# A change to a kernel

A Trainium2 kernel in raw Bass. Each change is traced through the code before it is run; then its result is given, and at the end why.

## The inputs

From the reference program:

~~~python
kernel_name = 'mk_perceiver_d2_seqx_r8_123c5b'
~~~

The reference program's inputs, by name, type and shape:

~~~text
x: float32 [64, 64, 128]
ctx_768: float32 [64, 128, 96]
mask_BxS2_bk0: bool [64, 128]
L0_xattn_ln_x_g: float32 [96]
L0_xattn_ln_x_b: float32 [96]
L0_xattn_ln_l_g: float32 [128]
L0_xattn_ln_l_b: float32 [128]
L0_xattn_qn_g: float32 [64]
L0_xattn_kn_g: float32 [64]
L0_xattn_Wq: float32 [128, 128]
L0_xattn_Wkv: float32 [256, 96]
L0_xattn_Wlkv: float32 [256, 128]
L0_xattn_Wo: float32 [128, 128]
L0_xattn_bo: float32 [128]
L0_attn_W_qkv: float32 [384, 128]
L0_ffn_ln_g: float32 [128]
L0_ffn_ln_b: float32 [128]
L0_ffn_bn_g: float32 [128]
L0_ffn_bn_b: float32 [128]
L0_ffn_bn_mean: float32 [128]
L0_ffn_bn_var: float32 [128]
L0_ffn_Wr: float32 [128, 8]
L0_ffn_br: float32 [8]
L0_ffn_W_down: float32 [8, 128, 64]
L0_ffn_b_down: float32 [8, 64]
L0_ffn_W_up: float32 [8, 64, 128]
L0_ffn_b_up: float32 [8, 128]
L1_xattn_Wq: float32 [128, 128]
L1_xattn_bq: float32 [128]
L1_xattn_Wk: float32 [96, 128]
L1_xattn_bk: float32 [128]
L1_xattn_Wv: float32 [96, 128]
L1_xattn_bv: float32 [128]
L1_xattn_Wo: float32 [128, 128]
L1_xattn_bo: float32 [128]
L1_attn_global_token: float32 [1, 1, 128]
L1_attn_qkv_w: float32 [384, 128]
L1_attn_proj_w: float32 [128, 128]
L1_attn_proj_b: float32 [128]
L1_ffn_router_w: float32 [8, 128]
L1_ffn_gate_w: float32 [8, 128, 256]
L1_ffn_gate_b: float32 [8, 256]
L1_ffn_up_w: float32 [8, 128, 256]
L1_ffn_up_b: float32 [8, 256]
L1_ffn_down_w: float32 [8, 256, 128]
L1_ffn_down_b: float32 [8, 128]
~~~

## The kernel

This version passes the check below. Parts that the changes do not touch are left out, as marked.

~~~python
from contextlib import ExitStack
import concourse.bass as bass
from concourse import mybir
ALU = mybir.AluOpType
ACT = mybir.ActivationFunctionType
F32 = mybir.dt.float32
BF16 = mybir.dt.bfloat16
U8 = mybir.dt.uint8
AX_X = mybir.AxisListType.X
P = 128
B, S, C = 64, 64, 128
TILES = B * S // P
M, CC = 128, 96
G = 4
GW = G * P
GROUPS = TILES // G
EPS = 1e-5
RMS_EPS = 1e-8
NEG = -1e30
HD0 = 64
NK0 = M + S
HP, HD = 8, 8
# ... lines 23 to 26 left out
E = 8
H0 = 64
CH0 = E * H0 // P
FC = 2
PAIR_TURNS = TILES // 2
GROUP_TURNS = GROUPS // 2
LNX_G, LNX_B, LNL_G, LNL_B, QN_G, KN_G, FLN_G, FLN_B, BN_G, BN_B, BN_M, BN_V, BQ4, BK4, GTOK = range(15)
BDOWN = 15
GATE_B = BDOWN + CH0
UP_B = GATE_B + E * FC
BV4H = UP_B + E * FC
NCOLS = BV4H + 2
BO0, BO4, BO5 = range(3)
def perceiver_kernel(nc, x, ctx, ctxT, mask, cols, rows, br, iota8, ident, headmask, sel2, qneg, e64, esel,
                     w_kv0, w_qkv0, w_o0, w_qkv1, w_r2, w_down2, w_up2, b_up2,
                     w_q4, w_k4, w_v4, w_o4, w_qkv5, w_o5, w_r6, w_gate6, w_up6, w_down6, b_down6, out):
    with ExitStack() as stack:
        def sb(name, shape, dt=F32):
            return stack.enter_context(nc.sbuf_tensor(name, shape, dt))
        def sem(name):
            return stack.enter_context(nc.semaphore(name))
        def two(name):
            return [sem(f"{name}_{s}") for s in range(2)]
        bank = [[stack.enter_context(nc.psum_tensor(f"bank{s}{i}", [P, 512], F32)) for i in range(2)] for s in range(2)]
        wide = [stack.enter_context(nc.psum_tensor(f"wide{s}", [P, 2, 512], F32)) for s in range(2)]
        x_sb = sb("x_sb", [P, TILES * C])
        ctx_sb = sb("ctx_sb", [P, B * CC])
        feat_T = sb("feat_T", [P, TILES * P])
        stats = sb("stats", [P, TILES * 6])
# ... lines 56 to 65 left out
        neg_half = sb("neg_half", [P, B])
        cols_sb = sb("cols_sb", [P, NCOLS])
        rows_sb = sb("rows_sb", [P, 3, C])
# ... lines 69 to 72 left out
        sel2_sb = sb("sel2_sb", [2, P], BF16)
# ... lines 74 to 77 left out
        mneg = sb("mneg", [2, TILES * M], BF16)
        wkv0 = sb("wkv0", [CC, 2 * C])
        wqkv0 = sb("wqkv0", [P, 3 * C])
        wo0 = sb("wo0", [P, C])
# ... lines 82 to 97 left out
        gq0 = sb("gq0", [P, 1])
        bq4s = sb("bq4s", [P, 1])
        def col(i):
            return cols_sb[:, i:i + 1]
        def pairs(name, shape, dt=F32):
            return [sb(f"{name}{s}", shape, dt) for s in range(2)]
        xn = pairs("xn", [P, G, C])
        xT = pairs("xT", [P, GW])
        xb = pairs("xb", [P, C])
# ... lines 107 to 109 left out
        sm = pairs("sm", [P, 64])
# ... lines 111 to 128 left out
        LOADED = 16 * len(loads)
        loaded_later = sem("loaded_later")
        LATER = 16 * len(later)
        lnT = [xT[s][:, 0:P] for s in range(2)]
        cnT = [xT[s][:, P:3 * P] for s in range(2)]
        qT0 = [xT[s][:, 3 * P:4 * P] for s in range(2)]
        flat = [[t[s][:, :, :].rearrange("p a b -> p (a b)") for s in range(2)] for t in (probs, probsT)]
        bigf = [big[s][:, :, :, :].rearrange("p a b c -> p (a b c)") for s in range(2)]
        p0 = [flat[0][s][:, 0:2 * NK0].rearrange("p (h k) -> p h k", h=2) for s in range(2)]
        kT0 = [flat[0][s][:, 512:896] for s in range(2)]
        oT0 = [flat[0][s][:, 896:1024] for s in range(2)]
        pT0 = [flat[1][s][:, 0:512] for s in range(2)]
        vc = [flat[1][s][:, 512:768] for s in range(2)]
        vl = [flat[1][s][:, 768:1024] for s in range(2)]
        qk0 = [bigf[s][:, 0:512] for s in range(2)]
        sq = [bigf[s][:, 512:1024] for s in range(2)]
        bq = [flat[0][s][:, 0:512] for s in range(2)]
        bk = [flat[0][s][:, 512:1024] for s in range(2)]
        bv = [flat[1][s][:, 0:512] for s in range(2)]
        bpT = [flat[1][s][:, 512:1024] for s in range(2)]
# ... lines 149 to 172 left out
        mst = pairs("mst", [2, M], BF16)
# ... lines 174 to 181 left out
        sg = [flat[0][0][:, 0:512], flat[0][0][:, 512:1024]]
        hf = [flat[0][1][:, 0:512], flat[0][1][:, 512:1024]]
        yacc = xn[0]
        a_normed, a_turned, a_lnT, a_proj, a_sq = sem("a_normed"), sem("a_turned"), sem("a_lnT"), sem("a_proj"), sem("a_sq")
        a_ss, a_ssm, a_rk, a_qkn, a_qkT = sem("a_ss"), sem("a_ssm"), sem("a_rk"), sem("a_qkn"), sem("a_qkT")
        a_qTs, a_scores, a_nmx, a_exp = sem("a_qTs"), sem("a_scores"), sem("a_nmx"), sem("a_exp")
        a_rden, a_pn, a_pT, a_pTs = sem("a_rden"), sem("a_pn"), sem("a_pT"), sem("a_pTs")
        a_oT, a_oTs, a_y, a_xb, a_upd = sem("a_oT"), sem("a_oTs"), sem("a_y"), sem("a_xb"), sem("a_upd")
# ... lines 190 to 214 left out
        KX = S + 1
        def xt(tile, n=1):
            return x_sb[:, bass.ds(tile * C, n * C)]
        def spread(ap, n):
            return ap.unsqueeze(len(ap.shape)).to_broadcast(list(ap.shape) + [n])
        def live(c):
            return 0 <= c < B
        def live_tile(i):
            return 0 <= i < TILES
        def run_slots(eng, k, slot):
            first = k * (B // 4)
            for c in range(-3, 6):
                slot(first, c)
            with eng.Fori(first, first + 13) as t:
                for c in range(6, 10):
                    slot(t, c)
            for c in range(6 + 13 * 4, B + 6):
                slot(first, c)
        @block.sync
        def _(sp):
            for dst, src in loads:
                sp.dma_start(dst, src).then_inc(loaded, 16)
            for dst, src in later:
                sp.dma_start(dst, src).then_inc(loaded_later, 16)
            for s in range(2):
                sp.dma_start(ctxT_s[s][:, :], ctxT[:, s * 2 * M:(s + 1) * 2 * M]).then_inc(d_ctx[s], 16)
            with sp.Fori(1, PAIR_TURNS) as t:
                for s in range(2):
                    sp.wait_ge(d_vp, 2 * t + s - 1)
                    sp.dma_start(ctxT_s[s][:, :], ctxT[:, bass.ds((2 * t + s) * 2 * M, 2 * M)]).then_inc(d_ctx[s], 16)
            with sp.Fori(0, GROUPS) as g:
                sp.wait_ge(f_upd, g + 1)
                sp.dma_start(out[:, bass.ds(g * G, G), :],
                             xt(g * G, G).rearrange("p (t c) -> p t c", c=C)).then_inc(stored, 16)
            sp.wait_ge(stored, 16 * GROUPS)
        @block.gpsimd
        def _(pool):
            nc.gpsimd.memset(neg_half[:, :], -0.5).then_inc(consts, 1)
            pool.wait_ge(consts, 1)
            def power(n, dst, width):
                pool.wait_ge(stat_var, n)
                nc.gpsimd.tensor_tensor(dst, st_v[:, 0:width], neg_half[:, 0:width], ALU.pow).then_inc(stat_rstd, 1)
            pool.wait_ge(loaded_later, LATER)
            power(1, rstd[:, :], TILES)
            power(2, crstd[:, :], B)
            with pool.Fori(0, PAIR_TURNS) as t:
                for s in range(2):
                    tile = 2 * t + s
                    pool.wait_ge(a_normed, 2 * t + s + 1)
                    nc.gpsimd.tensor_tensor(xb[s][:, :], xt(tile), rows_sb[:, BO0, :], ALU.add).then_inc(a_xb, 1)
                for s in range(2):
                    pool.wait_ge(a_ssm, 2 * t + s + 1)
                    nc.gpsimd.tensor_tensor(sm[s][:, 16:24], sm[s][:, 8:16], neg_half[:, 0:8],
                                            ALU.pow).then_inc(a_rk, 1)
            power(3, rstd[:, :], TILES)
            for s in range(2):
                nc.gpsimd.memset(pbd[s], 0.0).then_inc(b_zero, 1)
            power(4, rstd[:, :], TILES)
            pool.wait_ge(c_route, 1)
            nc.gpsimd.tensor_tensor(rt[:, 1:2], rt[:, 0:1], neg_half[:, 0:1], ALU.pow).then_inc(c_exp, 1)
            pool.wait_ge(c_spread_s, 1)
            with pool.Fori(0, GROUP_TURNS) as t:
                for s in range(2):
                    g = 2 * t + s
                    pool.wait_ge(c_h, 2 * CH0 * t + s + 1)
                    nc.gpsimd.tensor_copy(ctok[s].rearrange("p (b q) -> p b q", q=S),
                                          spread(coefT[:, bass.ds(g * 2 * G, 2 * G)], S)).then_inc(c_tok, 1)
            for k, bo, n in ((0, BO4, 5), (1, BO5, 6)):
                power(n, rstd[:, :], TILES)
                if k == 0:
                    for s in range(2):
                        nc.gpsimd.memset(vaug[s][:, :, :, 16:17], 1.0).then_inc(d_ones, 1)
                        nc.gpsimd.memset(on4[s][:, HP * HD:P], 0.0).then_inc(d_ones, 1)
                def pool_slot(t, c):
                    u, b, here = 4 * t + c, c % 2, 2 * t + c // 2
                    par = (c // 2 + 1) % 2
                    if b == 0 and live(c - 6):
                        pool.wait_ge(d_ys, 2 * t + (c - 6) // 2 + 1)
                        pool.wait_ge(d_xb, 2 * t + (c - 6) // 2 + 1)
                        tile = 2 * t + (c - 6) // 2 - k * TILES
                        nc.gpsimd.tensor_tensor(xt(tile), xt(tile), ysb[(c - 6) // 2 % 2][:, :], ALU.add).then_inc(d_upd, 1)
                    if live_tile(c // 2 + 1):
                        pool.wait_ge(d_qk, 2 * here + 3)
                        if live(c - 2):
                            pool.wait_ge(d_scores, u - 1)
                        nc.gpsimd.tensor_tensor(
                            big[par][:, b, :, :],
                            xT[par][:, 256 + b * S:256 + (b + 1) * S].unsqueeze(1).to_broadcast([P, 2 * HP, S]),
                            spread(hm_sb[:, :], S), ALU.mult).then_inc(d_qm, 1)
                    if b == 1 and live_tile(c // 2 + 2):
                        pool.wait_ge(d_normed, here + 3)
                        tile = here + 2 - k * TILES
                        nc.gpsimd.tensor_tensor(xt(tile), xt(tile), rows_sb[:, bo, :], ALU.add).then_inc(d_xb, 1)
                run_slots(pool, k, pool_slot)
            power(7, rstd[:, :], TILES)
        @block.scalar
        def _(act):
            ID, SQ, EXP = ACT.Identity, ACT.Square, ACT.Exp
            act.wait_ge(loaded, LOADED)
            act.wait_ge(loaded_later, LATER)
            act.wait_ge(vec, 2)
            with act.Fori(0, PAIR_TURNS) as t:
                for s in range(2):
                    T = bank[s][0]
                    act.wait_ge(a_turned, 2 * t + s + 1)
                    nc.scalar.activation(lnT[s], T[:, 0:P], ID, bias=col(LNL_B), scale=col(LNL_G))
                    nc.scalar.activation(cnT[s][0:CC, :], T[0:CC, P:3 * P], ID, bias=cols_sb[0:CC, LNX_B:LNX_B + 1],
                                         scale=cols_sb[0:CC, LNX_G:LNX_G + 1]).then_inc(a_lnT, 1)
                for s in range(2):
                    act.wait_ge(a_proj, 2 * t + s + 1)
                    nc.scalar.activation(sq[s][:, 0:256], wide[s][:, 1, 0:256], SQ)
                    nc.scalar.activation(sq[s][:, 256:512].rearrange("p (b k) -> p b k", b=2),
                                         wide[s][:, 0, :].rearrange("p (b k) -> p b k", b=2)[:, :, 0:P],
                                         SQ).then_inc(a_sq, 1)
                for s in range(2):
                    act.wait_ge(a_qkT, 2 * t + s + 1)
                    nc.scalar.activation(qT0[s], bank[s][0][:, 0:P], ID, scale=gq0[:, 0:1])
                    nc.scalar.activation(kT0[s], bank[s][0][:, P:4 * P], ID).then_inc(a_qTs, 1)
                for s in range(2):
                    act.wait_ge(a_nmx, 2 * t + s + 1)
                    for h in range(2):
                        ins = nc.scalar.activation(p0[s][:, h, :], (bank[s][1], wide[s][:, 0, :])[h][:, 0:NK0], EXP,
                                                   bias=sm[s][:, 24 + h:25 + h], scale=1.0,
                                                   accum_out=sm[s][:, 26 + h:27 + h])
                    ins.then_inc(a_exp, 1)
                for s in range(2):
                    act.wait_ge(a_pT, 2 * t + s + 1)
                    nc.scalar.activation(pT0[s][:, 0:2 * P], bank[s][0][:, 0:2 * P], ID)
                    nc.scalar.activation(pT0[s][0:S, 2 * P:4 * P], bank[s][0][0:S, 2 * P:4 * P], ID).then_inc(a_pTs, 1)
                for s in range(2):
                    act.wait_ge(a_oT, 2 * t + s + 1)
                    nc.scalar.activation(oT0[s], wide[s][:, 0, 0:P], ID).then_inc(a_oTs, 1)
            act.wait_ge(b_zero, 2)
            with act.Fori(0, GROUP_TURNS) as t:
                for s in range(2):
                    act.wait_ge(b_turned, 2 * t + s + 1)
                    nc.scalar.activation(xT[s][:, :], bank[s][0][:, :], ID).then_inc(b_xT, 1)
                for s in range(2):
                    act.wait_ge(b_qk, 2 * t + s + 1)
                    nc.scalar.activation(bq[s], wide[s][:, 0, :], ID, scale=SC1).then_inc(b_q, 1)
                for s in range(2):
                    act.wait_ge(b_sub, 2 * t + s + 1)
# ... lines 357 to 361 left out
                for s in range(2):
                    act.wait_ge(b_pT, 2 * t + s + 1)
                    nc.scalar.activation(bpT[s], wide[s][:, 1, :], ID).then_inc(b_pTs, 1)
            with act.Fori(0, GROUP_TURNS) as t:
                for s in range(2):
                    act.wait_ge(c_turned, 2 * t + s + 1)
                    nc.scalar.activation(feat_T[:, bass.ds((2 * t + s) * GW, GW)], bank[s][0][:, :], ID,
                                         bias=col(FLN_B), scale=col(FLN_G)).then_inc(c_z, 1)
            act.wait_ge(c_route, 2)
            nc.scalar.activation(ex[:, :], lg2[:, :], EXP, accum_out=rt64[:, 2:3]).then_inc(c_exp, 1)
            with act.Fori(0, GROUP_TURNS) as t:
                for c in range(CH0):
# ... lines 374 to 446 left out
        def _(dve):
            SUB, MUL, ADD, MAX = ALU.subtract, ALU.mult, ALU.add, ALU.max
            v = nc.vector
            done = [0]
            def link(ins):
                done[0] += 1
                ins.then_inc(vec, 1)
                dve.wait_ge(vec, done[0])
            def variance(src, mean_dst, n, a, b):
                link(v.tensor_tensor(st_a[:, 0:n], src[:, :, 1], src[:, :, 4], ADD))
                link(v.tensor_scalar(mean_dst, st_a[:, 0:n], 0.5, None, MUL))
                link(v.tensor_tensor(st_b[:, 0:n], src[:, :, 1], src[:, :, 4], SUB))
                link(v.tensor_tensor(st_c[:, 0:n], src[:, :, 2], src[:, :, 5], ADD))
                link(v.scalar_tensor_tensor(st_d[:, 0:n], st_b[:, 0:n], 0.25, st_b[:, 0:n], MUL, MUL))
                width = C if n == TILES else CC
                link(v.scalar_tensor_tensor(st_a[:, 0:n], st_c[:, 0:n], 1.0 / width, st_d[:, 0:n], MUL, ADD))
                done[0] += 1
                v.tensor_scalar(st_v[:, 0:n], st_a[:, 0:n], a, b, MUL, ADD).then_inc(vec, 1)
                dve.wait_ge(vec, done[0])
                v.tensor_scalar(st_a[:, 0:1], st_v[:, 0:1], 1.0, None, MUL).then_inc(stat_var, 1)
            TWICE = (1.0 + EPS, EPS * EPS)
            ONCE = (1.0, EPS)
            def normalise(dst, tile, n, normed):
                for j in range(n):
                    ins = v.tensor_scalar(dst[:, j, :], xt(tile + j), mean[:, bass.ds(tile + j, 1)],
                                          rstd[:, bass.ds(tile + j, 1)], SUB, MUL)
                ins.then_inc(normed, 1)
# ... lines 474 to 476 left out
            done[0] += 1
            v.scalar_tensor_tensor(gq0[:, :], col(QN_G), SC0, col(KN_G), MUL, MUL).then_inc(vec, 1)
            dve.wait_ge(vec, done[0])
            v.tensor_scalar(bq4s[:, :], col(BQ4), SC4, None, MUL).then_inc(d_bq, 1)
            for s in range(2):
                v.tensor_copy(xg[s][:, :, 0:1], spread(col(GTOK), 2).rearrange("p a b -> p b a")).then_inc(d_gtok, 1)
            for i in range(TILES):
                link(v.bn_stats(st[:, i, :], xt(i)))
# ... lines 485 to 487 left out
            dve.wait_ge(stat_rstd, 1)
            variance(cst, cmean[:, :], B, *ONCE)
            dve.wait_ge(stat_rstd, 2)
            with dve.Fori(0, PAIR_TURNS) as t:
                for s in range(2):
                    tile = 2 * t + s
                    for b in range(2):
                        v.tensor_scalar(xn[s][:, 1 + b, 0:CC], ctx_sb[:, bass.ds((2 * tile + b) * CC, CC)],
                                        cmean[:, bass.ds(2 * tile + b, 1)], crstd[:, bass.ds(2 * tile + b, 1)], SUB, MUL)
                    v.tensor_copy(mst[s][:, :], mneg[:, bass.ds(tile * M, M)])
                    normalise(xn[s], tile, 1, a_normed)
                for s in range(2):
                    dve.wait_ge(a_sq, 2 * t + s + 1)
                    v.tensor_reduce(sm[s][:, 0:8], sq[s].rearrange("p (h d) -> p h d", d=HD0), AX_X, ADD).then_inc(a_ss, 1)
                for s in range(2):
                    kv, ql = wide[s][:, 0, :].rearrange("p (b k) -> p b k", b=2), wide[s][:, 1, :]
                    v.tensor_copy(vc[s].rearrange("p (b k) -> p b k", b=2), kv[:, :, P:2 * P])
                    v.tensor_copy(vl[s][0:S, :], ql[0:S, 256:512])
                for s in range(2):
                    dve.wait_ge(a_ss, 2 * t + s + 1)
                    v.tensor_scalar(sm[s][:, 8:16], sm[s][:, 0:8], 1.0 / HD0, RMS_EPS * RMS_EPS, MUL, MAX).then_inc(a_ssm, 1)
                for s in range(2):
                    kv, ql = wide[s][:, 0, :].rearrange("p (b k) -> p b k", b=2), wide[s][:, 1, :]
                    dve.wait_ge(a_rk, 2 * t + s + 1)
                    v.tensor_tensor(qk0[s][:, 0:256].rearrange("p (h d) -> p h d", d=HD0),
                                    ql[:, 0:256].rearrange("p (h d) -> p h d", d=HD0),
                                    spread(sm[s][:, 16:20], HD0), MUL)
                    for b in range(2):
                        ins = v.tensor_tensor(qk0[s][:, 256 + b * P:256 + (b + 1) * P].rearrange("p (h d) -> p h d", d=HD0),
                                              kv[:, b, 0:P].rearrange("p (h d) -> p h d", d=HD0),
                                              spread(sm[s][:, 20 + 2 * b:22 + 2 * b], HD0), MUL)
                    ins.then_inc(a_qkn, 1)
                for s in range(2):
                    dve.wait_ge(a_scores, 2 * t + s + 1)
                    v.tensor_reduce(sm[s][:, 24:25], bank[s][1][:, 0:NK0], AX_X, MAX, negate=True)
                    v.tensor_reduce(sm[s][:, 25:26], wide[s][:, 0, 0:NK0], AX_X, MAX, negate=True).then_inc(a_nmx, 1)
                for s in range(2):
                    dve.wait_ge(a_exp, 2 * t + s + 1)
                    v.reciprocal(sm[s][:, 28:30], sm[s][:, 26:28]).then_inc(a_rden, 1)
                for s in range(2):
                    dve.wait_ge(a_rden, 2 * t + s + 1)
                    for h in range(2):
                        ins = v.tensor_scalar(p0[s][:, h, :], p0[s][:, h, :], sm[s][:, 28 + h:29 + h], None, MUL)
                    ins.then_inc(a_pn, 1)
                for s in range(2):
                    tile = 2 * t + s
                    dve.wait_ge(a_y, 2 * t + s + 1)
                    dve.wait_ge(a_xb, 2 * t + s + 1)
                    v.tensor_tensor(xt(tile), wide[s][:, 1, 0:C], xb[s][:, :], ADD).then_inc(a_upd, 1)
                for s in range(2):
                    dve.wait_ge(a_upd, 2 * t + s + 1)
                    ins = v.bn_stats(stats[:, bass.ds((2 * t + s) * 6, 6)], xt(2 * t + s))
            link(v.memset(st_a[:, 0:1], 0.0))
            variance(st, mean[:, :], TILES, *ONCE)
            dve.wait_ge(stat_rstd, 3)
            with dve.Fori(0, GROUP_TURNS) as t:
# ... lines 544 to 550 left out
                for s in range(2):
                    sc = bank[s][1][:, 0:G * S].rearrange("p (j k) -> p j k", k=S)
                    dve.wait_ge(b_scores, 2 * t + s + 1)
                    v.tensor_reduce(sm[s][:, 0:G], sc, AX_X, MAX).then_inc(b_nmx, 1)
                for s in range(2):
                    sc = bank[s][1][:, 0:G * S].rearrange("p (j k) -> p j k", k=S)
# ... lines 557 to 559 left out
                for s in range(2):
                    dve.wait_ge(b_exp, 2 * t + s + 1)
                    v.tensor_reduce(sm[s][:, 4:4 + G], pbd[s].rearrange("p (j k) -> p j k", k=P), AX_X,
                                    ADD).then_inc(b_den, 1)
                for s in range(2):
                    dve.wait_ge(b_den, 2 * t + s + 1)
# ... lines 566 to 675 left out
            def best(dst, kd, logits, m):
                link(v.tensor_reduce(m, logits, AX_X, MAX))
                link(v.tensor_tensor(dst, logits, spread(m, E), ALU.is_ge))
                link(v.tensor_tensor(dst, dst, iota_sb[:, :].unsqueeze(1).to_broadcast([P, TILES, E]), MUL))
                link(v.tensor_reduce(kd, dst, AX_X, MAX))
                link(v.tensor_tensor(dst, dst, spread(kd, E), ALU.is_equal))
# ... lines 682 to 695 left out
            with dve.Fori(0, GROUPS) as g:
                v.tensor_copy(wst[:, :], r_3f[:, bass.ds(g * G * E, G * E)]).then_inc(f_wst, 1)
                def accumulate(e):
                    dve.wait_ge(f_down, E * g + e + 1)
                    dve.wait_ge(f_acc, (E + 1) * g + e + 1)
                    for j in range(G):
                        ins = v.scalar_tensor_tensor(yacc[:, j, :], wide[0][:, e % 2, j * C:(j + 1) * C],
                                                     wst[:, j * E + e:j * E + e + 1], yacc[:, j, :], MUL, ADD)
                    ins.then_inc(f_acc, 1)
                for k in range(E * FC):
                    if k == 2:
                        dve.wait_ge(f_yb, g + 1)
                        v.tensor_tensor(yacc[:, :, :].rearrange("p j c -> p (j c)"), wide[1][:, 1, :], xt(g * G, G),
                                        ADD).then_inc(f_acc, 1)
                    dve.wait_ge(f_silu, E * FC * g + k + 1)
                    v.scalar_tensor_tensor(hf[k % 2], bank[k % 2][1][:, :], col(UP_B + k), sg[k % 2], ADD,
# ... lines 712 to 715 left out
                dve.wait_ge(f_acc, (E + 1) * g + E + 1)
                v.tensor_scalar(xt(g * G, G), yacc[:, :, :].rearrange("p j c -> p (j c)"), 1.0, None, MUL).then_inc(f_upd, 1)
                dve.wait_ge(f_upd, g + 1)
        @block.tensor
        def _(pe):
            mm, ident_ap = nc.tensor.matmul, id_sb[:, :]
            def turn_groups(t, normed, turned, banks):
                for s in range(2):
                    pe.wait_ge(normed, 2 * t + s + 1)
                    for j in range(G):
                        ins = nc.tensor.transpose(banks[s][:, j * P:(j + 1) * P], xn[s][:, j, :], ident_ap)
                    ins.then_inc(turned, 1)
            pe.wait_ge(loaded, LOADED)
            pe.wait_ge(loaded_later, LATER)
            pe.wait_ge(vec, 1)
            with pe.Fori(0, PAIR_TURNS) as t:
                for s in range(2):
                    pe.wait_ge(a_normed, 2 * t + s + 1)
                    T = bank[s][0]
                    nc.tensor.transpose(T[:, 0:P], xn[s][:, 0, :], ident_ap)
                    for b in range(2):
                        ins = nc.tensor.transpose(T[0:CC, (1 + b) * P:(2 + b) * P], xn[s][:, 1 + b, 0:CC], ident_ap)
                    ins.then_inc(a_turned, 1)
                for s in range(2):
                    pe.wait_ge(a_lnT, 2 * t + s + 1)
                    for b in range(2):
                        mm(wide[s][:, 0, b * 256:(b + 1) * 256], cnT[s][0:CC, b * M:(b + 1) * M], wkv0[:, :], start=True, stop=True)
                    mm(wide[s][:, 1, 0:256], lnT[s], wqkv0[:, 0:256], start=True, stop=True)
                    for b in range(2):
                        ins = mm(wide[s][0:S, 1, 256 + b * P:256 + (b + 1) * P], lnT[s][:, b * S:(b + 1) * S],
                                 wqkv0[:, 256:384], start=True, stop=True)
                    ins.then_inc(a_proj, 1)
                for s in range(2):
                    pe.wait_ge(a_qkn, 2 * t + s + 1)
                    for i in range(4):
                        ins = nc.tensor.transpose(bank[s][0][:, i * P:(i + 1) * P], qk0[s][:, i * P:(i + 1) * P], ident_ap)
                    ins.then_inc(a_qkT, 1)
                for s in range(2):
                    sc = [bank[s][1], wide[s][:, 0, :]]
                    pe.wait_ge(a_qTs, 2 * t + s + 1)
                    for h in range(2):
                        mm(sc[h][:, 0:M], sel2_sb[:, :], mst[s][:, :], start=True,
                           stop=False, skip_group_check=True)
                    for h in range(2):
                        d = slice(h * HD0, (h + 1) * HD0)
                        for b in range(2):
                            q = slice(b * S, (b + 1) * S)
                            mm(sc[h][q, 0:M], qT0[s][d, q], kT0[s][d, P + b * M:P + (b + 1) * M],
                               start=False, stop=True, skip_group_check=True)
                            ins = mm(sc[h][q, M:NK0], qT0[s][d, q], kT0[s][d, q],
                                     start=False, stop=True, skip_group_check=True)
                    ins.then_inc(a_scores, 1)
                for s in range(2):
                    pe.wait_ge(a_pn, 2 * t + s + 1)
                    T = bank[s][0]
                    for h in range(2):
                        nc.tensor.transpose(T[:, h * P:(h + 1) * P], p0[s][:, h, 0:M], ident_ap)
                        ins = nc.tensor.transpose(T[0:S, (2 + h) * P:(3 + h) * P], p0[s][:, h, M:NK0], ident_ap)
                    ins.then_inc(a_pT, 1)
                for s in range(2):
                    pe.wait_ge(a_pTs, 2 * t + s + 1)
                    for h in range(2):
                        d = slice(h * HD0, (h + 1) * HD0)
                        for b in range(2):
                            q = slice(b * S, (b + 1) * S)
                            o = wide[s][d, 0, q]
                            mm(o, vc[s][:, b * P + h * HD0:b * P + (h + 1) * HD0],
                               pT0[s][:, h * P + b * S:h * P + (b + 1) * S], start=True, stop=False)
                            ins = mm(o, vl[s][0:S, b * P + h * HD0:b * P + (h + 1) * HD0],
                                     pT0[s][0:S, (2 + h) * P + b * S:(2 + h) * P + (b + 1) * S], start=False, stop=True)
                    ins.then_inc(a_oT, 1)
                for s in range(2):
                    pe.wait_ge(a_oTs, 2 * t + s + 1)
                    mm(wide[s][:, 1, 0:C], oT0[s], wo0[:, :], start=True, stop=True).then_inc(a_y, 1)
            with pe.Fori(0, GROUP_TURNS) as t:
                turn_groups(t, b_normed, b_turned, [bank[0][0], bank[1][0]])
                for s in range(2):
                    pe.wait_ge(b_xT, 2 * t + s + 1)
                    mm(wide[s][:, 0, :], wqkv1[:, 0:P], xT[s][:, :], start=True, stop=True)
                    mm(wide[s][:, 1, :], wqkv1[:, P:2 * P], xT[s][:, :], start=True, stop=True).then_inc(b_qk, 1)
                    for j in range(G):
                        ins = mm(bank[s][0][:, j * P:(j + 1) * P], xT[s][:, j * P:(j + 1) * P], wqkv1[:, 2 * P:3 * P],
# ... lines 798 to 943 left out
                def gate_up(k):
                    mm(bank[k % 2][0][:, :], wgate6[:, k, :], xg_T, start=True, stop=True)
                    mm(bank[k % 2][1][:, :], wup6[:, k, :], xg_T, start=True, stop=True).then_inc(f_gu, 1)
                def down(k):
                    e, f = k // FC, k % FC
                    pe.wait_ge(f_h, E * FC * g + k + 1)
                    for j in range(G):
                        ins = mm(wide[0][:, e % 2, j * C:(j + 1) * C], hf[k % 2][:, j * P:(j + 1) * P], wdown6[:, k, :],
                                 start=(f == 0 and j == 0), stop=(f == FC - 1), skip_group_check=True)
                    if f == FC - 1:
                        ins.then_inc(f_down, 1)
# ... lines 955 to 970 left out
def kernel(**inputs):
# ... lines 972 to 977 left out
    def column(a):
        c = np.zeros((P, 1), f32)
        c[:a.shape[0], 0] = a
        return c
    vectors = [column(i["L0_xattn_" + n]) for n in ("ln_x_g", "ln_x_b", "ln_l_g", "ln_l_b")]
    vectors += [column(np.tile(i["L0_xattn_" + n], 2)) for n in ("qn_g", "kn_g")]
# ... lines 984 to 989 left out
    def heads(w):
        w = w.reshape(HP, 2, HD, C).transpose(0, 2, 1, 3).reshape(HP * HD, 2, C)
        return np.concatenate([w, np.zeros_like(w)])
# ... lines 993 to 995 left out
    e64 = np.tile(np.arange(S + 1) == S, 4).astype(bf16)[None, :]
# ... lines 997 to 1027 left out
    args = [nc.dram_tensor(f"in_{k}", a.shape, mybir.dt.from_np(a.dtype), kind="ExternalInput").ap()
            for k, a in arrays.items()]
    out = nc.dram_tensor("out", (P, TILES, C), F32, kind="ExternalOutput").ap()
# ... lines 1031 to 1034 left out
~~~

## The check

Each version is built for the chip and then run in the instruction-level simulator with its race detector on. The run must end, and the outputs must be finite and agree with the reference within bounds. A version can fail by a data race, a semaphore race, a deadlock, NaN or inf, wrong values, a read of memory that it has not written, or a refusal by the build. The simulator fills memory that was never written with NaN and refuses most reads of bytes that still belong to an earlier tile.

## Change 1, to the kernel above

~~~diff
--- before.py
+++ after.py
@@ -129,6 +129,9 @@
         LOADED = 16 * len(loads)
         loaded_later = sem("loaded_later")
         LATER = 16 * len(later)
+        T1_ps, T2_ps, T3_ps, OY_ps = bank[0][0], bank[0][1], bank[1][0], bank[1][1]
+        KV_ps, QL_ps = wide[0][:, 0, :].rearrange("p (b k) -> p b k", b=2), wide[0][:, 1, :]
+        S0_ps = wide[1]
         lnT = [xT[s][:, 0:P] for s in range(2)]
         cnT = [xT[s][:, P:3 * P] for s in range(2)]
         qT0 = [xT[s][:, 3 * P:4 * P] for s in range(2)]
@@ -138,10 +141,11 @@
         kT0 = [flat[0][s][:, 512:896] for s in range(2)]
         oT0 = [flat[0][s][:, 896:1024] for s in range(2)]
         pT0 = [flat[1][s][:, 0:512] for s in range(2)]
-        vc = [flat[1][s][:, 512:768] for s in range(2)]
-        vl = [flat[1][s][:, 768:1024] for s in range(2)]
         qk0 = [bigf[s][:, 0:512] for s in range(2)]
         sq = [bigf[s][:, 512:1024] for s in range(2)]
+        vc = [feat_T[:, i * 512:i * 512 + 256] for i in range(4)]
+        vl = [feat_T[:, i * 512 + 256:(i + 1) * 512] for i in range(4)]
+        raw = [feat_T[:, 2048 + s * 512:2048 + (s + 1) * 512] for s in range(2)]
         bq = [flat[0][s][:, 0:512] for s in range(2)]
         bk = [flat[0][s][:, 512:1024] for s in range(2)]
         bv = [flat[1][s][:, 0:512] for s in range(2)]
@@ -182,6 +186,7 @@
         sg = [flat[0][0][:, 0:512], flat[0][0][:, 512:1024]]
         hf = [flat[0][1][:, 0:512], flat[0][1][:, 512:1024]]
         yacc = xn[0]
+        a_raw, a_vals = sem("a_raw"), sem("a_vals")
         a_normed, a_turned, a_lnT, a_proj, a_sq = sem("a_normed"), sem("a_turned"), sem("a_lnT"), sem("a_proj"), sem("a_sq")
         a_ss, a_ssm, a_rk, a_qkn, a_qkT = sem("a_ss"), sem("a_ssm"), sem("a_rk"), sem("a_qkn"), sem("a_qkT")
         a_qTs, a_scores, a_nmx, a_exp = sem("a_qTs"), sem("a_scores"), sem("a_nmx"), sem("a_exp")
@@ -221,6 +226,14 @@
             return 0 <= c < B
         def live_tile(i):
             return 0 <= i < TILES
+        def run_tiles(eng, slot):
+            for c in range(-1, 5):
+                slot(0, c)
+            with eng.Fori(0, 6) as t:
+                for c in range(5, 9):
+                    slot(t, c)
+            for c in range(29, TILES + 5):
+                slot(0, c)
         def run_slots(eng, k, slot):
             first = k * (B // 4)
             for c in range(-3, 6):
@@ -257,15 +270,17 @@
             pool.wait_ge(loaded_later, LATER)
             power(1, rstd[:, :], TILES)
             power(2, crstd[:, :], B)
-            with pool.Fori(0, PAIR_TURNS) as t:
-                for s in range(2):
-                    tile = 2 * t + s
-                    pool.wait_ge(a_normed, 2 * t + s + 1)
-                    nc.gpsimd.tensor_tensor(xb[s][:, :], xt(tile), rows_sb[:, BO0, :], ALU.add).then_inc(a_xb, 1)
-                for s in range(2):
-                    pool.wait_ge(a_ssm, 2 * t + s + 1)
-                    nc.gpsimd.tensor_tensor(sm[s][:, 16:24], sm[s][:, 8:16], neg_half[:, 0:8],
+            def pool_tile_slot(t, c):
+                u = 4 * t + c
+                if live_tile(c):
+                    pool.wait_ge(a_normed, u + 1)
+                    nc.gpsimd.tensor_tensor(xt(u), xt(u), rows_sb[:, BO0, :], ALU.add).then_inc(a_xb, 1)
+                    pool.wait_ge(a_raw, u + 1)
+                    nc.gpsimd.tensor_tensor(sq[c % 2], raw[c % 2], raw[c % 2], ALU.mult).then_inc(a_sq, 1)
+                    pool.wait_ge(a_ssm, u + 1)
+                    nc.gpsimd.tensor_tensor(sm[c % 2][:, 16:24], sm[c % 2][:, 8:16], neg_half[:, 0:8],
                                             ALU.pow).then_inc(a_rk, 1)
+            run_tiles(pool, pool_tile_slot)
             power(3, rstd[:, :], TILES)
             for s in range(2):
                 nc.gpsimd.memset(pbd[s], 0.0).then_inc(b_zero, 1)
@@ -309,41 +324,41 @@
             power(7, rstd[:, :], TILES)
         @block.scalar
         def _(act):
-            ID, SQ, EXP = ACT.Identity, ACT.Square, ACT.Exp
+            ID, EXP = ACT.Identity, ACT.Exp
             act.wait_ge(loaded, LOADED)
             act.wait_ge(loaded_later, LATER)
             act.wait_ge(vec, 2)
-            with act.Fori(0, PAIR_TURNS) as t:
-                for s in range(2):
-                    T = bank[s][0]
-                    act.wait_ge(a_turned, 2 * t + s + 1)
-                    nc.scalar.activation(lnT[s], T[:, 0:P], ID, bias=col(LNL_B), scale=col(LNL_G))
-                    nc.scalar.activation(cnT[s][0:CC, :], T[0:CC, P:3 * P], ID, bias=cols_sb[0:CC, LNX_B:LNX_B + 1],
+            def act_tile_slot(t, c):
+                u, s = 4 * t + c, c % 2
+                if live_tile(c):
+                    act.wait_ge(a_turned, u + 1)
+                    nc.scalar.activation(lnT[s], T1_ps[:, 0:P], ID, bias=col(LNL_B), scale=col(LNL_G))
+                    nc.scalar.activation(cnT[s][0:CC, :], T1_ps[0:CC, P:3 * P], ID, bias=cols_sb[0:CC, LNX_B:LNX_B + 1],
                                          scale=cols_sb[0:CC, LNX_G:LNX_G + 1]).then_inc(a_lnT, 1)
-                for s in range(2):
-                    act.wait_ge(a_proj, 2 * t + s + 1)
-                    nc.scalar.activation(sq[s][:, 0:256], wide[s][:, 1, 0:256], SQ)
-                    nc.scalar.activation(sq[s][:, 256:512].rearrange("p (b k) -> p b k", b=2),
-                                         wide[s][:, 0, :].rearrange("p (b k) -> p b k", b=2)[:, :, 0:P],
-                                         SQ).then_inc(a_sq, 1)
-                for s in range(2):
-                    act.wait_ge(a_qkT, 2 * t + s + 1)
-                    nc.scalar.activation(qT0[s], bank[s][0][:, 0:P], ID, scale=gq0[:, 0:1])
-                    nc.scalar.activation(kT0[s], bank[s][0][:, P:4 * P], ID).then_inc(a_qTs, 1)
-                for s in range(2):
-                    act.wait_ge(a_nmx, 2 * t + s + 1)
+                if live_tile(c - 4):
+                    act.wait_ge(a_pT, u - 3)
+                    nc.scalar.activation(pT0[s][:, 0:2 * P], T3_ps[:, 0:2 * P], ID)
+                    nc.scalar.activation(pT0[s][0:S, 2 * P:4 * P], T3_ps[0:S, 2 * P:4 * P], ID).then_inc(a_pTs, 1)
+                if live_tile(c - 3):
+                    act.wait_ge(a_nmx, u - 2)
+                    q = (c - 3) % 2
                     for h in range(2):
-                        ins = nc.scalar.activation(p0[s][:, h, :], (bank[s][1], wide[s][:, 0, :])[h][:, 0:NK0], EXP,
-                                                   bias=sm[s][:, 24 + h:25 + h], scale=1.0,
-                                                   accum_out=sm[s][:, 26 + h:27 + h])
+                        ins = nc.scalar.activation(p0[q][:, h, :], S0_ps[:, h, 0:NK0], EXP,
+                                                   bias=sm[q][:, 24 + h:25 + h], scale=1.0,
+                                                   accum_out=sm[q][:, 26 + h:27 + h])
                     ins.then_inc(a_exp, 1)
-                for s in range(2):
-                    act.wait_ge(a_pT, 2 * t + s + 1)
-                    nc.scalar.activation(pT0[s][:, 0:2 * P], bank[s][0][:, 0:2 * P], ID)
-                    nc.scalar.activation(pT0[s][0:S, 2 * P:4 * P], bank[s][0][0:S, 2 * P:4 * P], ID).then_inc(a_pTs, 1)
-                for s in range(2):
-                    act.wait_ge(a_oT, 2 * t + s + 1)
-                    nc.scalar.activation(oT0[s], wide[s][:, 0, 0:P], ID).then_inc(a_oTs, 1)
+                if live_tile(c - 2):
+                    act.wait_ge(a_qkT, u - 1)
+                    nc.scalar.activation(qT0[s], T2_ps[:, 0:P], ID, scale=gq0[:, 0:1])
+                    nc.scalar.activation(kT0[s], T2_ps[:, P:4 * P], ID).then_inc(a_qTs, 1)
+                if live_tile(c - 4):
+                    act.wait_ge(a_oT, u - 3)
+                    nc.scalar.activation(oT0[s], OY_ps[:, 0:P], ID).then_inc(a_oTs, 1)
+                if live_tile(c):
+                    act.wait_ge(a_proj, u + 1)
+                    nc.scalar.activation(vc[c % 4].rearrange("p (b k) -> p b k", b=2), KV_ps[:, :, P:2 * P], ID)
+                    nc.scalar.activation(vl[c % 4][0:S, :], QL_ps[0:S, 256:512], ID).then_inc(a_vals, 1)
+            run_tiles(act, act_tile_slot)
             act.wait_ge(b_zero, 2)
             with act.Fori(0, GROUP_TURNS) as t:
                 for s in range(2):
@@ -488,55 +503,52 @@
             dve.wait_ge(stat_rstd, 1)
             variance(cst, cmean[:, :], B, *ONCE)
             dve.wait_ge(stat_rstd, 2)
-            with dve.Fori(0, PAIR_TURNS) as t:
-                for s in range(2):
-                    tile = 2 * t + s
+            def dve_tile_slot(t, c):
+                u, s = 4 * t + c, c % 2
+                if live_tile(c - 1):
+                    q = 1 - s
+                    dve.wait_ge(a_rk, u)
+                    if live_tile(c - 3):
+                        dve.wait_ge(a_qkT, u - 2)
+                    v.tensor_tensor(qk0[q].rearrange("p (h d) -> p h d", d=HD0), raw[q].rearrange("p (h d) -> p h d", d=HD0),
+                                    spread(sm[q][:, 16:24], HD0), MUL).then_inc(a_qkn, 1)
+                if live_tile(c - 3):
+                    dve.wait_ge(a_scores, u - 2)
+                    q = 1 - s
+                    v.tensor_reduce(sm[q][:, 24:26], S0_ps[:, :, 0:NK0], AX_X, MAX, negate=True).then_inc(a_nmx, 1)
+                if live_tile(c + 1):
+                    tile, q = u + 1, 1 - s
+                    if live_tile(c - 1):
+                        dve.wait_ge(a_turned, u)
                     for b in range(2):
-                        v.tensor_scalar(xn[s][:, 1 + b, 0:CC], ctx_sb[:, bass.ds((2 * tile + b) * CC, CC)],
+                        v.tensor_scalar(xn[q][:, 1 + b, 0:CC], ctx_sb[:, bass.ds((2 * tile + b) * CC, CC)],
                                         cmean[:, bass.ds(2 * tile + b, 1)], crstd[:, bass.ds(2 * tile + b, 1)], SUB, MUL)
-                    v.tensor_copy(mst[s][:, :], mneg[:, bass.ds(tile * M, M)])
-                    normalise(xn[s], tile, 1, a_normed)
-                for s in range(2):
-                    dve.wait_ge(a_sq, 2 * t + s + 1)
+                    normalise(xn[q], tile, 1, a_normed)
+                if live_tile(c - 3):
+                    q = 1 - s
+                    dve.wait_ge(a_exp, u - 2)
+                    v.reciprocal(sm[q][:, 28:30], sm[q][:, 26:28]).then_inc(a_rden, 1)
+                    dve.wait_ge(a_rden, u - 2)
+                    for h in range(2):
+                        ins = v.tensor_scalar(p0[q][:, h, :], p0[q][:, h, :], sm[q][:, 28 + h:29 + h], None, MUL)
+                    ins.then_inc(a_pn, 1)
+                if live_tile(c):
+                    dve.wait_ge(a_proj, u + 1)
+                    v.tensor_copy(raw[s][:, 0:256], QL_ps[:, 0:256])
+                    v.tensor_copy(raw[s][:, 256:512].rearrange("p (b k) -> p b k", b=2), KV_ps[:, :, 0:P]).then_inc(a_raw, 1)
+                if live_tile(c - 4):
+                    dve.wait_ge(a_y, u - 3)
+                    dve.wait_ge(a_xb, u - 3)
+                    v.tensor_tensor(xt(u - 4), OY_ps[:, P:2 * P], xt(u - 4), ADD).then_inc(a_upd, 1)
+                if live_tile(c):
+                    dve.wait_ge(a_sq, u + 1)
                     v.tensor_reduce(sm[s][:, 0:8], sq[s].rearrange("p (h d) -> p h d", d=HD0), AX_X, ADD).then_inc(a_ss, 1)
-                for s in range(2):
-                    kv, ql = wide[s][:, 0, :].rearrange("p (b k) -> p b k", b=2), wide[s][:, 1, :]
-                    v.tensor_copy(vc[s].rearrange("p (b k) -> p b k", b=2), kv[:, :, P:2 * P])
-                    v.tensor_copy(vl[s][0:S, :], ql[0:S, 256:512])
-                for s in range(2):
-                    dve.wait_ge(a_ss, 2 * t + s + 1)
+                    dve.wait_ge(a_ss, u + 1)
                     v.tensor_scalar(sm[s][:, 8:16], sm[s][:, 0:8], 1.0 / HD0, RMS_EPS * RMS_EPS, MUL, MAX).then_inc(a_ssm, 1)
-                for s in range(2):
-                    kv, ql = wide[s][:, 0, :].rearrange("p (b k) -> p b k", b=2), wide[s][:, 1, :]
-                    dve.wait_ge(a_rk, 2 * t + s + 1)
-                    v.tensor_tensor(qk0[s][:, 0:256].rearrange("p (h d) -> p h d", d=HD0),
-                                    ql[:, 0:256].rearrange("p (h d) -> p h d", d=HD0),
-                                    spread(sm[s][:, 16:20], HD0), MUL)
-                    for b in range(2):
-                        ins = v.tensor_tensor(qk0[s][:, 256 + b * P:256 + (b + 1) * P].rearrange("p (h d) -> p h d", d=HD0),
-                                              kv[:, b, 0:P].rearrange("p (h d) -> p h d", d=HD0),
-                                              spread(sm[s][:, 20 + 2 * b:22 + 2 * b], HD0), MUL)
-                    ins.then_inc(a_qkn, 1)
-                for s in range(2):
-                    dve.wait_ge(a_scores, 2 * t + s + 1)
-                    v.tensor_reduce(sm[s][:, 24:25], bank[s][1][:, 0:NK0], AX_X, MAX, negate=True)
-                    v.tensor_reduce(sm[s][:, 25:26], wide[s][:, 0, 0:NK0], AX_X, MAX, negate=True).then_inc(a_nmx, 1)
-                for s in range(2):
-                    dve.wait_ge(a_exp, 2 * t + s + 1)
-                    v.reciprocal(sm[s][:, 28:30], sm[s][:, 26:28]).then_inc(a_rden, 1)
-                for s in range(2):
-                    dve.wait_ge(a_rden, 2 * t + s + 1)
-                    for h in range(2):
-                        ins = v.tensor_scalar(p0[s][:, h, :], p0[s][:, h, :], sm[s][:, 28 + h:29 + h], None, MUL)
-                    ins.then_inc(a_pn, 1)
-                for s in range(2):
-                    tile = 2 * t + s
-                    dve.wait_ge(a_y, 2 * t + s + 1)
-                    dve.wait_ge(a_xb, 2 * t + s + 1)
-                    v.tensor_tensor(xt(tile), wide[s][:, 1, 0:C], xb[s][:, :], ADD).then_inc(a_upd, 1)
-                for s in range(2):
-                    dve.wait_ge(a_upd, 2 * t + s + 1)
-                    ins = v.bn_stats(stats[:, bass.ds((2 * t + s) * 6, 6)], xt(2 * t + s))
+                if live_tile(c - 4):
+                    dve.wait_ge(a_upd, u - 3)
+                    v.bn_stats(stats[:, bass.ds((u - 4) * 6, 6)], xt(u - 4))
+            run_tiles(dve, dve_tile_slot)
             link(v.memset(st_a[:, 0:1], 0.0))
             variance(st, mean[:, :], TILES, *ONCE)
             dve.wait_ge(stat_rstd, 3)
@@ -728,65 +740,76 @@
             pe.wait_ge(loaded, LOADED)
             pe.wait_ge(loaded_later, LATER)
             pe.wait_ge(vec, 1)
-            with pe.Fori(0, PAIR_TURNS) as t:
-                for s in range(2):
-                    pe.wait_ge(a_normed, 2 * t + s + 1)
-                    T = bank[s][0]
-                    nc.tensor.transpose(T[:, 0:P], xn[s][:, 0, :], ident_ap)
+            def pe_tile_slot(t, c):
+                u, s = 4 * t + c, c % 2
+                if live_tile(c):
+                    pe.wait_ge(a_normed, u + 1)
+                    if live_tile(c - 1):
+                        pe.wait_ge(a_lnT, u)
+                    nc.tensor.transpose(T1_ps[:, 0:P], xn[s][:, 0, :], ident_ap)
                     for b in range(2):
-                        ins = nc.tensor.transpose(T[0:CC, (1 + b) * P:(2 + b) * P], xn[s][:, 1 + b, 0:CC], ident_ap)
+                        ins = nc.tensor.transpose(T1_ps[0:CC, (1 + b) * P:(2 + b) * P], xn[s][:, 1 + b, 0:CC], ident_ap)
                     ins.then_inc(a_turned, 1)
-                for s in range(2):
-                    pe.wait_ge(a_lnT, 2 * t + s + 1)
-                    for b in range(2):
-                        mm(wide[s][:, 0, b * 256:(b + 1) * 256], cnT[s][0:CC, b * M:(b + 1) * M], wkv0[:, :], start=True, stop=True)
-                    mm(wide[s][:, 1, 0:256], lnT[s], wqkv0[:, 0:256], start=True, stop=True)
-                    for b in range(2):
-                        ins = mm(wide[s][0:S, 1, 256 + b * P:256 + (b + 1) * P], lnT[s][:, b * S:(b + 1) * S],
-                                 wqkv0[:, 256:384], start=True, stop=True)
-                    ins.then_inc(a_proj, 1)
-                for s in range(2):
-                    pe.wait_ge(a_qkn, 2 * t + s + 1)
-                    for i in range(4):
-                        ins = nc.tensor.transpose(bank[s][0][:, i * P:(i + 1) * P], qk0[s][:, i * P:(i + 1) * P], ident_ap)
-                    ins.then_inc(a_qkT, 1)
-                for s in range(2):
-                    sc = [bank[s][1], wide[s][:, 0, :]]
-                    pe.wait_ge(a_qTs, 2 * t + s + 1)
+                if live_tile(c - 4):
+                    pe.wait_ge(a_pn, u - 3)
                     for h in range(2):
-                        mm(sc[h][:, 0:M], sel2_sb[:, :], mst[s][:, :], start=True,
+                        nc.tensor.transpose(T3_ps[:, h * P:(h + 1) * P], p0[s][:, h, 0:M], ident_ap)
+                        ins = nc.tensor.transpose(T3_ps[0:S, (2 + h) * P:(3 + h) * P], p0[s][:, h, M:NK0], ident_ap)
+                    ins.then_inc(a_pT, 1)
+                if live_tile(c - 3):
+                    q = 1 - s
+                    pe.wait_ge(a_qTs, u - 2)
+                    if live_tile(c - 4):
+                        pe.wait_ge(a_exp, u - 3)
+                    for h in range(2):
+                        mm(S0_ps[:, h, 0:M], sel2_sb[:, :], mneg[:, bass.ds((u - 3) * M, M)], start=True,
                            stop=False, skip_group_check=True)
                     for h in range(2):
                         d = slice(h * HD0, (h + 1) * HD0)
                         for b in range(2):
-                            q = slice(b * S, (b + 1) * S)
-                            mm(sc[h][q, 0:M], qT0[s][d, q], kT0[s][d, P + b * M:P + (b + 1) * M],
+                            tok = slice(b * S, (b + 1) * S)
+                            mm(S0_ps[tok, h, 0:M], qT0[q][d, tok], kT0[q][d, P + b * M:P + (b + 1) * M],
                                start=False, stop=True, skip_group_check=True)
-                            ins = mm(sc[h][q, M:NK0], qT0[s][d, q], kT0[s][d, q],
+                            ins = mm(S0_ps[tok, h, M:NK0], qT0[q][d, tok], kT0[q][d, tok],
                                      start=False, stop=True, skip_group_check=True)
                     ins.then_inc(a_scores, 1)
-                for s in range(2):
-                    pe.wait_ge(a_pn, 2 * t + s + 1)
-                    T = bank[s][0]
-                    for h in range(2):
-                        nc.tensor.transpose(T[:, h * P:(h + 1) * P], p0[s][:, h, 0:M], ident_ap)
-                        ins = nc.tensor.transpose(T[0:S, (2 + h) * P:(3 + h) * P], p0[s][:, h, M:NK0], ident_ap)
-                    ins.then_inc(a_pT, 1)
-                for s in range(2):
-                    pe.wait_ge(a_pTs, 2 * t + s + 1)
+                if live_tile(c - 2):
+                    pe.wait_ge(a_qkn, u - 1)
+                    if live_tile(c - 3):
+                        pe.wait_ge(a_qTs, u - 2)
+                    for i in range(4):
+                        ins = nc.tensor.transpose(T2_ps[:, i * P:(i + 1) * P], qk0[s][:, i * P:(i + 1) * P], ident_ap)
+                    ins.then_inc(a_qkT, 1)
+                if live_tile(c - 4):
+                    pe.wait_ge(a_pTs, u - 3)
+                    pe.wait_ge(a_vals, u - 3)
+                    if live_tile(c - 5):
+                        pe.wait_ge(a_upd, u - 4)
                     for h in range(2):
                         d = slice(h * HD0, (h + 1) * HD0)
                         for b in range(2):
-                            q = slice(b * S, (b + 1) * S)
-                            o = wide[s][d, 0, q]
-                            mm(o, vc[s][:, b * P + h * HD0:b * P + (h + 1) * HD0],
+                            tok = slice(b * S, (b + 1) * S)
+                            mm(OY_ps[d, tok], vc[c % 4][:, b * P + h * HD0:b * P + (h + 1) * HD0],
                                pT0[s][:, h * P + b * S:h * P + (b + 1) * S], start=True, stop=False)
-                            ins = mm(o, vl[s][0:S, b * P + h * HD0:b * P + (h + 1) * HD0],
+                            ins = mm(OY_ps[d, tok], vl[c % 4][0:S, b * P + h * HD0:b * P + (h + 1) * HD0],
                                      pT0[s][0:S, (2 + h) * P + b * S:(2 + h) * P + (b + 1) * S], start=False, stop=True)
                     ins.then_inc(a_oT, 1)
-                for s in range(2):
-                    pe.wait_ge(a_oTs, 2 * t + s + 1)
-                    mm(wide[s][:, 1, 0:C], oT0[s], wo0[:, :], start=True, stop=True).then_inc(a_y, 1)
+                if live_tile(c):
+                    pe.wait_ge(a_lnT, u + 1)
+                    if live_tile(c - 1):
+                        pe.wait_ge(a_raw, u)
+                        pe.wait_ge(a_vals, u)
+                    for b in range(2):
+                        mm(KV_ps[:, b, :], cnT[s][0:CC, b * M:(b + 1) * M], wkv0[:, :], start=True, stop=True)
+                    mm(QL_ps[:, 0:256], lnT[s], wqkv0[:, 0:256], start=True, stop=True)
+                    for b in range(2):
+                        ins = mm(QL_ps[0:S, 256 + b * P:256 + (b + 1) * P], lnT[s][:, b * S:(b + 1) * S],
+                                 wqkv0[:, 256:384], start=True, stop=True)
+                    ins.then_inc(a_proj, 1)
+                if live_tile(c - 4):
+                    pe.wait_ge(a_oTs, u - 3)
+                    mm(OY_ps[:, P:2 * P], oT0[s], wo0[:, :], start=True, stop=True).then_inc(a_y, 1)
+            run_tiles(pe, pe_tile_slot)
             with pe.Fori(0, GROUP_TURNS) as t:
                 turn_groups(t, b_normed, b_turned, [bank[0][0], bank[1][0]])
                 for s in range(2):
~~~

### Trace

1. Hunks in order.
   - Names for banks: T1 = bank00, T2 = bank01, T3 = bank10, OY = bank11, KV/QL = the two banks of wide0, S0 = wide1.
   - `vc`, `vl` (four slots) move into `feat_T`, and `raw` (two) is new there.
   - New semaphores `a_raw`, `a_vals`.
   - `run_tiles`.
   - Pool: in-place `xt(u)` add, squares of `raw`, `pow`.
   - ACT: tile slots, `SQ` dropped, value copies added.
   - DVE: tile slots, raw copies, one fused max, `mst` copy dropped.
   - PE: tile slots, with `mneg` sliced directly.

2. Trip counts. TILES = 32. `run_tiles` gives c = -1..4, then t = 0..5 with c = 5..8, so u = 5..28, then c = 29..36. All u from -1 to 36 occur once. Inside the loop every liveness test is true, including `live_tile(c - 5)` at c=5. u and c agree mod 4, so `c % 2` and `c % 4` name the right slot. At c=35 tile 31 leaves the last stage; c=36 does nothing. No tile is lost.

3. Does the order of waits close a cycle? Take slot c=10.
   - PE: turn 10 needs `a_normed` 11 (DVE slot 9) and `a_lnT` 10 (ACT slot 9). pT 6 needs `a_pn` 7 (DVE slot 9). Scores 7 need `a_qTs` 8 and `a_exp` 7, both ACT slot 9.
   - DVE: qkn 9 needs `a_rk` 10 (Pool slot 9) and `a_qkT` 8 (PE slot 9). Max 7 follows scores 7. Then normalise 11.
   - ACT exp 7 follows max 7; DVE pn 7 follows exp 7.
   - PE qkT 8 needs qkn 8 (DVE slot 9). oT 6 needs pTs 6 (ACT, before exp 7), `a_vals` 7 and `a_upd` 6 (DVE slot 9). proj 10 needs lnT 10, `a_raw` 10 and `a_vals` 10, all slot 9 or earlier in this one.
   - DVE raw 10 follows proj 10. y 6 follows oTs 6. Pool needs only DVE steps already passed.
   Each wait points backward. At c=0 and c=4 the nested liveness tests omit waits on tiles that do not exist; at c=32..35 only counts up to 32 are awaited. No deadlock.

4. PSUM reuse with one copy per stage.
   - T1: rewritten after `pe.wait_ge(a_lnT, u)`.
   - T2: after `a_qTs` of tile c-3.
   - T3: PE waited `a_pTs` of tile c-5 in the previous slot before its oT.
   - S0: after `a_exp` of c-4, itself after the max of c-4.
   - OY: oT and y share the bank. y waits `a_oTs`; the next oT waits `a_upd`.
   - KV/QL: `a_raw` and `a_vals` both awaited before the next proj.
   Each overwrite has a closing line.

5. Accumulation in OY. Each pair `start=True`, then `start=False`, is adjacent, so a later clear touches only finished sums. In S0 the mask matmul starts each bank over columns 0:128. The self part at 128:192 then finds clear bits and overwrites, which is the Trainium skill's PSUM rule on `first_mm`: it clears the whole bank's bits on the quadrants that the matmul writes. Values stay as before.

6. SBUF reuse.
   - `vc[c % 4]`: ACT writes tile 10 into slot 2, last read by PE for tile 6. ACT waited `a_oT` of tile 6 earlier in that slot.
   - `raw[0]` for tile 10: Pool's read of tile 8 was covered by `a_sq`; DVE's own qkn 8 ran in slot 9, and DVE waits `a_proj` 11, after PE saw `a_qkn` 9.
   - `sq`: Pool rewrites after `a_ssm` of c-2.
   - `sm[16:24]` for tile 10: DVE read it in qkn 8. Pool waits `a_raw` 11, after proj 10, after PE saw `a_qkn` 9.
   - `qk0`: guarded by `a_qkT` of c-3.
   - `xn`: guarded by `a_turned` of c-1.
   - `lnT`, `cnT`: ACT waited `a_proj` of c-2.
   - `qT0`, `kT0`: ACT saw `a_nmx` of c-4, which follows `a_scores` of c-4.
   - `p0`: ACT saw `a_pT` of c-5 one slot earlier.
   - `oT0`: y of c-6 was consumed before oT 6's `a_upd` wait.
   All ordered.

7. Are same-engine reads on DVE fenced? qkn reads `raw` after the chain `a_raw` → Pool → `a_ssm` → `a_rk`. `sm[0:8]` is fenced by `a_ss`, `sm[28:30]` by `a_rden`, `xt` by `a_upd`. Yes.

8. `xt(u)` in place: Pool adds after `a_normed` u+1, which fires when DVE has read the tile. DVE adds y after `a_xb`. Bias and residual are each added once.

9. Data layout. `raw` holds q, self-k, then two context-k blocks; `sq` keeps this order, and `sm[16:24]` scales eight heads in it. The fused max reads [P, 2, 192] into two columns, as the two old reduces did. `vl` is written and read on 0:64 only, so no unwritten rows are read.

10. `feat_T` has 4096 columns; 3072 are used. Stage c writes it after stage b, long after oT 31. An earlier alias is not printed. `p0` uses 384 columns, clear of `kT0` at 512.

11. `mneg` read by PE directly: its writer is left out. PE waits `loaded`, `loaded_later` and `vec` 1. A preparation on DVE before the tile loop would also precede `a_normed`. The slice is [2, 128] bf16, legal beside bf16 `sel2_sb`. A remaining `SQ` in the left-out ACT lines cannot be seen.

12. Engine legality: Pool touches only `raw`, `sq`, `sm`, `xt` and `rows_sb`, all SBUF. DVE's qkn has two SBUF inputs, both starting at partition 0.

13. Can ACT and DVE meet in KV/QL? Both wait only `a_proj` u+1. ACT reads KV columns 128:256 of each block, then QL; DVE reads QL, then KV columns 0:128. Nothing orders them. The Trainium skill's PSUM page says ScalarE and VectorE reads of one bank and quadrant collide on silicon, even at disjoint columns. So a hazard on hardware exists. In the simulator these are reads of disjoint bytes with no write between, which is not an ordinary data race; whether its bank check counts two reads is not shown. The removed code ordered these readers by `a_sq`.

14. Weighing: waits, counts, slots and values all close. The riskiest new access is the shared KV/QL read; PE's overwrite is closed by `pe.wait_ge(a_raw, u)` and `pe.wait_ge(a_vals, u)`, but the read pair itself is unordered. A failure would most likely be a bank conflict there. A pass is forecast, with that doubt kept.

Verdict before the run: it passes the check (chance of passing: 66 in 100).

### Result

The version failed with a data race.

~~~text
PsumBankConflict: PSUM bank conflict (core 0): Activation READ(wide0) and the earlier DVE READ(wide0) both use PSUM bank 4, partitions 0-31, and nothing orders them: the earlier instruction is DVE instruction #125 and engine Activation is only synchronized with DVE instructions through #120.
Prior Instruction I-1853 : DVE TensorCopy out=[dt.float32@feat_T_set+2304:[[4096, 128], [1, 256]]] in=[dt.float32@wide0_set:[[1024, 128], [256, 2], [1, 128]]]  update:S[a_raw]++1
Current Instruction I-628 : ACT Activation wait:S[a_proj]>=1 out=[dt.float32@feat_T_set:[[4096, 128], [1, 256]]] in=[dt.float32@wide0_set+128:[[1024, 128], [256, 2], [1, 128]], 0, 1, 0] func=ActivationFunctionType.Identity 
~~~

## Trying a fix

Step 13 found this fault. DVE #125 is the `raw` copy from KV, bank 4 of `wide0`. ACT's `vc` copy from it waits only `a_proj` >= 1, so ACT knows DVE through #120. ACT must await `a_raw`, whose increment also follows DVE's QL read.

~~~diff
--- before.py
+++ after.py
@@ -357,4 +357,5 @@
                 if live_tile(c):
                     act.wait_ge(a_proj, u + 1)
+                    act.wait_ge(a_raw, u + 1)
                     nc.scalar.activation(vc[c % 4].rearrange("p (b k) -> p b k", b=2), KV_ps[:, :, P:2 * P], ID)
                     nc.scalar.activation(vl[c % 4][0:S, :], QL_ps[0:S, 256:512], ID).then_inc(a_vals, 1)
~~~

Both value copies now follow both `raw` copies of their tile, and the next projection already awaits `a_vals`, so KV and QL have one reader at a time. The new wait closes no cycle: before `a_raw` DVE needs from ACT at most `a_exp` of tile c-3, issued earlier in the slot. Other banks have closing waits. A left-out alias or the `mneg` writer could still hide a second fault, but a pass is likely. Chance of passing: 87 in 100.

The patched version passed the check.

The run bears out the added `act.wait_ge(a_raw, u + 1)`: the conflict is gone and no second fault shows, though the patched version was not run on a chip. The patch cures the fault. The single wait orders ACT's reads behind DVE's in both the KV and the QL bank, and no other hunk changed. It gives up any overlap of ACT's value copies with DVE's `raw` copies of the same tile.

## Why change 1 failed

The rule goes by bank and partitions, not by bytes: two engines' reads of one PSUM bank and quadrant need an order even at disjoint columns, as the message and the Trainium skill's PSUM page both say. A chip is exposed too: that page measured overlapping ScalarE and VectorE reads of this kind on trn2, with error 1004 and mostly wrong data. Before the change, `a_sq` protected these readers.

The trace in hindsight. Step 13 found the exact pair and then set it aside: "In the simulator these are reads of disjoint bytes with no write between, which is not an ordinary data race". It left open whether the bank check counts two reads, though the PSUM page that it cited includes reads against reads, at disjoint columns too. With only `a_proj` ahead of both engines in the printed code, that was reason enough to forecast a failure.

Step 14 said rightly that `pe.wait_ge(a_raw, u)` and `pe.wait_ge(a_vals, u)` close PE's overwrite, that the read pair is unordered, and that a failure would most likely be a bank conflict there. Its slip was to say that the waits "all close" and to forecast a pass with that pair still open. Step 4 tested overwrites, not pairs of readers. Step 12's list of what Pool touches leaves out `neg_half`, which its `pow` reads; that is in SBUF too, so the step's conclusion stands.

To carry over. When PSUM evacuation is split between ScalarE and VectorE, list every pair of accesses by different engines to one bank and quadrant, two reads at disjoint columns included, and find the wait or chain of waits that orders each pair. A shared wait on the producing matmul orders neither reader against the other.
